# A change to a kernel

A Trainium2 kernel in Tile. Each change is traced through the code before it is run; then its result is given, and at the end why.

## The kernel

This version passes the check below.

~~~python
from contextlib import ExitStack
import concourse.bass as bass
import concourse.tile as tile
from concourse import mybir
from concourse._compat import with_exitstack
from concourse.bass import ts
from concourse.masks import make_identity
F32 = mybir.dt.float32
BF16 = mybir.dt.bfloat16
AF = mybir.ActivationFunctionType
ALU = mybir.AluOpType
AX = mybir.AxisListType
P = 128
GROUP = 512
BPG = GROUP // P
BAND = 8
QBLK = 16
EPS = 1e-5
SIXTH = 1.0 / 6.0
@with_exitstack
def preln_xpos_retention_fp4_ffn_kernel(
    ctx: ExitStack,
    tc: tile.TileContext,
    x: bass.AP,
    w_q: bass.AP,
    w_k: bass.AP,
    w_v: bass.AP,
    w_gate: bass.AP,
    w_up: bass.AP,
    w_down: bass.AP,
    rope: bass.AP,
    decay: bass.AP,
    out: bass.AP,
):
    nc = tc.nc
    B, L, H = x.shape
    F = w_gate.shape[0]
    HC = H // P
    NB = L // P
    NG = L // GROUP
    FH = F // 2
    FC = -(-F // P)
    WR = 88
    WC = F // WR
    cpool = ctx.enter_context(tc.tile_pool(name="consts", bufs=1))
    act_p = ctx.enter_context(tc.tile_pool(name="acts", bufs=4))
    prob_p = ctx.enter_context(tc.tile_pool(name="probs", bufs=2))
    ffn_p = ctx.enter_context(tc.tile_pool(name="ffn", bufs=2))
    small = ctx.enter_context(tc.tile_pool(name="small", bufs=4))
    ps_s = ctx.enter_context(tc.tile_pool(name="ps_s", bufs=2, space=bass.MemoryType.PSUM))
    ps_t = ctx.enter_context(tc.tile_pool(name="ps_t", bufs=2, space=bass.MemoryType.PSUM))
    ps_m = ctx.enter_context(tc.tile_pool(name="ps_m", bufs=2, space=bass.MemoryType.PSUM))
    x_tiles = {}
    def load_x(b, g):
        if b >= B:
            return
        t = act_p.tile([P, BPG, H], F32, tag="x", bufs=5, name=f"x_{b}_{g}")
        nc.sync.dma_start(
            t, x[b, g * GROUP : (g + 1) * GROUP, :].rearrange("(c p) d -> p c d", p=P)
        )
        x_tiles[b, g] = t
    load_x(0, 0)
    ident = cpool.tile([P, P], F32, name="ident")
    make_identity(nc, ident)
    neg_half = cpool.tile([P, BPG], F32, name="neg_half")
    nc.gpsimd.memset(neg_half, -0.5)
    w_pair = {}
    for name, src in (("q", w_q), ("k", w_k)):
        raw = prob_p.tile([P, L], F32, tag="p", name=f"w{name}_raw")[:, : HC * H]
        raw = raw.rearrange("p (c d) -> p c d", c=HC)
        nc.sync.dma_start(raw, src.rearrange("(c p) d -> p c d", p=P))
        t = cpool.tile([P, HC, 2, H // 2], F32, name=f"w{name}_pair")
        for half in range(2):
            nc.vector.tensor_copy(t[:, :, half, :], raw[:, :, half::2])
        w_pair[name] = t
    wv_sb = cpool.tile([P, HC, H], F32, name="wv_sb")
    nc.sync.dma_start(wv_sb, w_v.rearrange("(c p) d -> p c d", p=P))
    rope_sb = cpool.tile([P, 4, L], F32, name="rope_sb")
    for g in range(NG):
        nc.sync.dma_start(
            rope_sb[:, :, ts(g, GROUP)],
            rope[:, :, g * GROUP : (g + 1) * GROUP].rearrange("t p l -> p t l"),
        )
        if g + 1 < NG:
            load_x(0, g + 1)
    decay_sb = cpool.tile([P, 2 * BAND + 1, P], F32, name="decay_sb")
    nc.sync.dma_start(decay_sb, decay)
    wg_t = cpool.tile([P, HC, F], F32, name="wg_t")
    wu_t = cpool.tile([P, HC, F], F32, name="wu_t")
    wd_t = cpool.tile([P, FC, H], F32, name="wd_t")
    def layernorm_scale(mv, n, name):
        r = small.tile([P, BPG], F32, tag="rstd", name=f"rstd_{name}")
        nc.vector.tensor_scalar(r[:, :n], mv[:, :n, 1], EPS, None, ALU.add)
        nc.gpsimd.tensor_tensor(r[:, :n], r[:, :n], neg_half[:, :n], ALU.pow)
        return r
    def fp4(t, rows, n, name):
        nb = n // QBLK
        v = t[:rows, :n]
        v3 = v.rearrange("p (k e) -> p k e", e=QBLK)
        amax = small.tile([P, F // QBLK], F32, tag="amax", bufs=2, name=f"amax_{name}")[:rows, :nb]
        y = small.tile([P, F // QBLK], F32, tag="sixth", bufs=2, name=f"sixth_{name}")[:rows, :nb]
        res = small.tile([P, F // QBLK], F32, tag="res", bufs=2, name=f"res_{name}")[:rows, :nb]
        scale = small.tile([P, F // QBLK], F32, tag="scale", name=f"scale_{name}")[:rows, :nb]
        inv = small.tile([P, F // QBLK], F32, tag="inv", bufs=2, name=f"inv_{name}")[:rows, :nb]
        nc.vector.tensor_reduce(amax, v3, AX.X, ALU.max, apply_absolute_value=True)
        nc.vector.tensor_scalar(y, amax, SIXTH, None, ALU.mult)
        nc.vector.scalar_tensor_tensor(res, y, -4.0, amax, ALU.mult, ALU.add)
        nc.vector.scalar_tensor_tensor(res, y, -2.0, res, ALU.mult, ALU.add)
        nc.vector.scalar_tensor_tensor(scale, res, SIXTH, y, ALU.mult, ALU.add)
        nc.vector.tensor_scalar(scale, scale, 1e-12, None, ALU.max)
        nc.vector.reciprocal(inv, scale)
        nc.gpsimd.tensor_tensor(
            v3, v3, inv.unsqueeze(2).broadcast_to([rows, nb, QBLK]), ALU.mult
        )
        mag = ffn_p.tile([P, F], F32, tag="mag", name=f"mag_{name}")[:rows, :n]
        sgn = ffn_p.tile([P, F], BF16, tag="sgn", name=f"sgn_{name}")[:rows, :n]
        lo = ffn_p.tile([P, F], BF16, tag="lo", name=f"lo_{name}")[:rows, :n]
        hi = ffn_p.tile([P, F], BF16, tag="hi", name=f"hi_{name}")[:rows, :n]
        nc.scalar.activation(mag, v, AF.Abs)
        nc.scalar.activation(sgn, v, AF.Sign)
        nc.vector.tensor_scalar(hi, mag, 5.0, 2.0, ALU.is_gt, ALU.mult)
        for mid in (3.5, 2.5):
            nc.vector.scalar_tensor_tensor(hi, mag, mid, hi, ALU.is_gt, ALU.add)
        nc.vector.tensor_scalar(lo, mag, 1.75, None, ALU.is_gt)
        for mid in (1.25, 0.75, 0.25):
            nc.vector.scalar_tensor_tensor(lo, mag, mid, lo, ALU.is_gt, ALU.add)
        nc.vector.scalar_tensor_tensor(hi, lo, 0.5, hi, ALU.mult, ALU.add)
        nc.gpsimd.tensor_tensor(hi, hi, sgn, ALU.mult)
        nc.gpsimd.tensor_tensor(
            v3,
            hi.rearrange("p (k e) -> p k e", e=QBLK),
            scale.unsqueeze(2).broadcast_to([rows, nb, QBLK]),
            ALU.mult,
        )
    def ffn_weights():
        for name, src, dst in (("g", w_gate, wg_t), ("u", w_up, wu_t)):
            raw = prob_p.tile([P, L], F32, tag="p", name=f"w{name}_rows")
            nc.sync.dma_start(
                raw[:WR, : WC * H].rearrange("p (c k) -> p c k", c=WC),
                src.rearrange("(c p) k -> p c k", p=WR),
            )
            for c2 in range(WC // 2):
                fp4(raw[:, c2 * 2 * H : (c2 + 1) * 2 * H], WR, 2 * H, f"w{name}{c2}")
                pt = ps_t.tile([P, 512], F32, tag="t", name=f"pt_w{name}{c2}")
                for kc in range(HC):
                    for j in range(2):
                        nc.tensor.transpose(
                            pt[:, (kc * 2 + j) * WR : (kc * 2 + j + 1) * WR],
                            raw[:WR, (c2 * 2 + j) * H + kc * P : (c2 * 2 + j) * H + (kc + 1) * P],
                            ident[:WR, :WR],
                        )
                nc.scalar.copy(
                    dst[:, :, c2 * 2 * WR : (c2 + 1) * 2 * WR],
                    pt[:, : HC * 2 * WR].rearrange("p (k r) -> p k r", k=HC),
                )
        raw = prob_p.tile([P, L], F32, tag="p", name="wd_rows")
        nc.sync.dma_start(
            raw[:, : HC * F].rearrange("p (c k) -> p c k", c=HC),
            w_down.rearrange("(c p) k -> p c k", p=P),
        )
        for c in range(HC):
            fp4(raw[:, c * F : (c + 1) * F], P, F, f"wd{c}")
        for fc in range(FC):
            w = min(P, F - fc * P)
            pt = ps_t.tile([P, 512], F32, tag="t", name=f"pt_wd{fc}")
            for c in range(HC):
                nc.tensor.transpose(
                    pt[:w, ts(c, P)], raw[:, c * F + fc * P : c * F + fc * P + w], ident
                )
            nc.scalar.copy(wd_t[:w, fc, :], pt[:w, :H])
    qt, kt, vt = {}, {}, {}
    def project(b, g):
        xt = x_tiles[b, g]
        mv = small.tile([P, BPG, 2], F32, tag="mv4", bufs=2, name=f"mv_{b}_{g}")
        for c in range(BPG):
            st = small.tile([P, 6], F32, tag="st", name=f"st_{b}_{g}_{c}")
            nc.vector.bn_stats(st, xt[:, c, :])
            nc.vector.bn_aggr(mv[:, c, :], st)
        rstd = layernorm_scale(mv, BPG, f"a{b}_{g}")
        xn_t = act_p.tile([P, HC, GROUP], F32, tag="xn_t", bufs=2, name=f"xnt_{b}_{g}")
        for c2 in range(BPG // 2):
            pt = ps_t.tile([P, HC, 2, P], F32, tag="t", name=f"pt_x_{b}_{g}_{c2}")
            for j in range(2):
                c = c2 * 2 + j
                xn = ffn_p.tile([P, H], F32, tag="xn", bufs=1, name=f"xn_{b}_{g}_{c}")
                nc.vector.tensor_scalar(
                    xn, xt[:, c, :], mv[:, c, 0:1], rstd[:, c : c + 1], ALU.subtract, ALU.mult
                )
                for hc in range(HC):
                    nc.tensor.transpose(pt[:, hc, j, :], xn[:, ts(hc, P)], ident)
            nc.scalar.copy(
                xn_t[:, :, c2 * 2 * P : (c2 + 1) * 2 * P], pt.rearrange("p h j t -> p h (j t)")
            )
        for name, dst, row in (("q", qt, 0), ("k", kt, 2)):
            cos = rope_sb[:, row, ts(g, GROUP)]
            sin = rope_sb[:, row + 1, ts(g, GROUP)]
            pp = ps_s.tile([P, 2, GROUP], F32, tag="s", name=f"pp_{name}_{b}_{g}")
            for half in range(2):
                for hc in range(HC):
                    nc.tensor.matmul(
                        pp[:, half, :],
                        w_pair[name][:, hc, half, :],
                        xn_t[:, hc, :],
                        start=(hc == 0),
                        stop=(hc == HC - 1),
                    )
            t = act_p.tile([P, 2, GROUP], F32, tag=f"{name}t", name=f"{name}t_{b}_{g}")
            for half, (op, other) in enumerate(((ALU.subtract, 1), (ALU.add, 0))):
                rot = act_p.tile([P, GROUP], F32, tag="rot", bufs=2, name=f"rot_{name}{half}_{b}_{g}")
                nc.vector.tensor_tensor(t[:, half, :], pp[:, half, :], cos, ALU.mult)
                nc.vector.tensor_tensor(rot, pp[:, other, :], sin, ALU.mult)
                nc.gpsimd.tensor_tensor(t[:, half, :], t[:, half, :], rot, op)
            dst[b, g] = t
        v = act_p.tile([P, BPG, H], F32, tag="vt", name=f"v_{b}_{g}")
        for c2 in range(BPG // 2):
            pv = ps_m.tile([P, 2, H], F32, tag="m", name=f"pv_{b}_{g}_{c2}")
            for j in range(2):
                for hc in range(HC):
                    nc.tensor.matmul(
                        pv[:, j, :],
                        xn_t[:, hc, ts(c2 * 2 + j, P)],
                        wv_sb[:, hc, :],
                        start=(hc == 0),
                        stop=(hc == HC - 1),
                    )
            nc.scalar.copy(v[:, c2 * 2 : (c2 + 1) * 2, :], pv)
        vt[b, g] = v
    prob = {}
    def scores(n):
        b, i = divmod(n, NB)
        q = qt[b, i // BPG]
        pss = []
        m2 = small.tile([P, 2], F32, tag="m2", name=f"m2_{n}")
        for half in range(2):
            ps = ps_s.tile([P, 2, GROUP], F32, tag="s", name=f"s_{n}_{half}")
            for dc in range(2):
                for j in range(2):
                    nc.tensor.matmul(
                        ps[:, j, :],
                        q[:, dc, ts(i % BPG, P)],
                        kt[b, half * 2 + j][:, dc, :],
                        start=(dc == 0),
                        stop=(dc == 1),
                    )
            nc.vector.tensor_reduce(m2[:, half : half + 1], ps, AX.XY, ALU.max)
            pss.append(ps)
        nmax = small.tile([P, 1], F32, tag="nmax", name=f"nmax_{n}")
        nc.vector.tensor_reduce(nmax, m2, AX.X, ALU.max, negate=True)
        pr = prob_p.tile([P, L], F32, tag="p", name=f"p_{n}")
        sums = small.tile([P, 2], F32, tag="sums", name=f"sums_{n}")
        for half in range(2):
            nc.scalar.activation(
                pr[:, half * 2 * GROUP : (half + 1) * 2 * GROUP],
                pss[half].rearrange("p j k -> p (j k)"),
                AF.Exp,
                bias=nmax,
                accum_out=sums[:, half : half + 1],
            )
        prob[n] = (pr, sums)
    mid = {}
    def attend(n):
        b, i = divmod(n, NB)
        pr, sums = prob.pop(n)
        lo, hi = max(0, i - BAND), min(NB - 1, i + BAND)
        po = ps_m.tile([P, H], F32, tag="m", name=f"o_{n}")
        for j0 in range(lo, hi + 1, 4):
            w = min(4, hi + 1 - j0)
            pt = ps_t.tile([P, 4, P], F32, tag="t", name=f"pt_p_{n}_{j0}")
            for j in range(w):
                nc.tensor.transpose(pt[:, j, :], pr[:, ts(j0 + j, P)], ident)
            p_t = prob_p.tile([P, 4, P], F32, tag="p_t", bufs=4, name=f"p_t_{n}_{j0}")
            d0 = j0 - i + BAND
            nc.vector.tensor_tensor(p_t[:, :w, :], pt[:, :w, :], decay_sb[:, d0 : d0 + w, :], ALU.mult)
            for j in range(w):
                k = j0 + j
                nc.tensor.matmul(
                    po,
                    p_t[:, j, :],
                    vt[b, k // BPG][:, k % BPG, :],
                    start=(k == lo),
                    stop=(k == hi),
                )
        rs = small.tile([P, 1], F32, tag="rs", name=f"rs_{n}")
        nc.vector.tensor_tensor(rs, sums[:, 0:1], sums[:, 1:2], ALU.add)
        nc.vector.reciprocal(rs, rs)
        x1 = ffn_p.tile([P, H], F32, tag="x1", bufs=4, name=f"x1_{n}")
        nc.vector.scalar_tensor_tensor(
            x1, po, rs, x_tiles[b, i // BPG][:, i % BPG, :], ALU.mult, ALU.add
        )
        st = small.tile([P, 6], F32, tag="st", name=f"st2_{n}")
        mv = small.tile([P, 1, 2], F32, tag="mv1", bufs=2, name=f"mv2_{n}")
        nc.vector.bn_stats(st, x1)
        nc.vector.bn_aggr(mv[:, 0, :], st)
        rstd = layernorm_scale(mv, 1, f"f{n}")
        xq = ffn_p.tile([P, H], F32, tag="xq", name=f"xq_{n}")
        nc.vector.tensor_scalar(xq, x1, mv[:, 0, 0:1], rstd[:, 0:1], ALU.subtract, ALU.mult)
        fp4(xq, P, H, f"x{n}")
        mid[n] = (x1, xq)
    hid = {}
    def gate_up(n):
        x1, xq = mid.pop(n)
        pt = ps_t.tile([P, HC, P], F32, tag="t", name=f"pt_xq_{n}")
        for hc in range(HC):
            nc.tensor.transpose(pt[:, hc, :], xq[:, ts(hc, P)], ident)
        xq_t = ffn_p.tile([P, HC, P], F32, tag="xq_t", name=f"xq_t_{n}")
        nc.scalar.copy(xq_t, pt)
        sl = ffn_p.tile([P, F], F32, tag="silu", bufs=1, name=f"silu_{n}")
        h = ffn_p.tile([P, F], F32, tag="h", name=f"h_{n}")
        for half in range(2):
            cols = ts(half, FH)
            for w, last in ((wg_t, False), (wu_t, True)):
                pm = ps_m.tile([P, FH], F32, tag="m", name=f"gu_{n}_{half}_{int(last)}")
                for hc in range(HC):
                    nc.tensor.matmul(
                        pm, xq_t[:, hc, :], w[:, hc, cols], start=(hc == 0), stop=(hc == HC - 1)
                    )
                if last:
                    nc.vector.tensor_tensor(h[:, cols], pm, sl[:, cols], ALU.mult)
                else:
                    nc.scalar.activation(sl[:, cols], pm, AF.Silu)
        fp4(h, P, F, f"h{n}")
        hid[n] = (x1, h)
    def down(n):
        b, i = divmod(n, NB)
        x1, h = hid.pop(n)
        h_t = ffn_p.tile([P, FC, P], F32, tag="h_t", bufs=1, name=f"h_t_{n}")
        for f0 in range(0, FC, 4):
            nf = min(4, FC - f0)
            pt = ps_t.tile([P, 4, P], F32, tag="t", name=f"pt_h_{n}_{f0}")
            full = 0
            for j in range(nf):
                w = min(P, F - (f0 + j) * P)
                full += w == P
                nc.tensor.transpose(
                    pt[:w, j, :], h[:, (f0 + j) * P : (f0 + j) * P + w], ident
                )
            nc.scalar.copy(h_t[:, f0 : f0 + full, :], pt[:, :full, :])
            if full < nf:
                w = F - (FC - 1) * P
                nc.scalar.copy(h_t[:w, FC - 1, :], pt[:w, nf - 1, :])
        pd = ps_m.tile([P, H], F32, tag="m", name=f"d_{n}")
        for fc in range(FC):
            w = min(P, F - fc * P)
            nc.tensor.matmul(pd, h_t[:w, fc, :], wd_t[:w, fc, :], start=(fc == 0), stop=(fc == FC - 1))
        o = ffn_p.tile([P, H], F32, tag="o", name=f"out_{n}")
        nc.vector.tensor_tensor(o, pd, x1, ALU.add)
        nc.sync.dma_start(out[b, ts(i, P), :], o)
    total = B * NB
    for n in range(total + 3):
        b, i = divmod(n, NB)
        first = n < total and i == 0
        if first:
            if n >= 1:
                attend(n - 1)
            for g in range(NG):
                project(b, g)
            load_x(b + 1, 0)
        if n < total:
            scores(n)
        if n == 0:
            ffn_weights()
        if not first and 0 <= n - 1 < total:
            attend(n - 1)
            bp, ip = divmod(n - 1, NB)
            if ip % BPG == BPG - 1 and ip // BPG + 1 < NG:
                load_x(bp + 1, ip // BPG + 1)
        if 0 <= n - 2 < total:
            gate_up(n - 2)
        if 0 <= n - 3 < total:
            down(n - 3)
def _rope_tables(np, L, D):
    f4 = np.float32
    half = D // 2
    at = np.arange(L, dtype=f4)
    base = ((np.arange(0, D, 2, dtype=f4) + f4(0.4 * D)) / f4(1.4 * D)).astype(np.float64)
    power = (at / f4(512.0)).astype(np.float64)
    scale = (base[:, None] ** power[None, :]).astype(f4)
    expo = (np.arange(half, dtype=f4) / f4(half)).astype(np.float64)
    inv_freq = f4(1.0) / (10000.0**expo).astype(f4)
    angle = (inv_freq[:, None] * at[None, :]).astype(np.float64)
    cos, sin = np.cos(angle).astype(f4), np.sin(angle).astype(f4)
    inverse = f4(1.0) / scale
    return np.ascontiguousarray(np.stack([cos * scale, sin * scale, cos * inverse, sin * inverse]))
def _decay_blocks(np):
    at = np.arange(P)
    away = np.arange(-BAND, BAND + 1) * P
    d = np.abs(away[None, :, None] + at[:, None, None] - at[None, None, :])
    return (np.float64(np.float32(0.9)) ** d).astype(np.float32)
_INS = [
    "L0_attn_X", "L0_attn_W_Q", "L0_attn_W_K", "L0_attn_W_V",
    "L0_ffn_w_gate", "L0_ffn_w_up", "L0_ffn_w_down",
]
def kernel(**inputs):
    import numpy as _np
    import concourse.bacc as _bacc
    from concourse.bass_utils import run_bass_kernel_spmd as _run
    nc = _bacc.Bacc("TRN2", target_bir_lowering=False, num_devices=1)
    given = {name: _np.ascontiguousarray(inputs[name]) for name in _INS}
    shape = given["L0_attn_X"].shape
    given["rope"] = _rope_tables(_np, shape[1], shape[2])
    given["decay"] = _decay_blocks(_np)
    arrays, args = {}, []
    for name, a in given.items():
        arrays[f"in_{name}_dram"] = a
        args.append(
            nc.dram_tensor(f"in_{name}_dram", a.shape, mybir.dt.from_np(a.dtype), kind="ExternalInput").ap()
        )
    args.append(nc.dram_tensor("out_0_dram", shape, F32, kind="ExternalOutput").ap())
    with tile.TileContext(nc) as tc:
        preln_xpos_retention_fp4_ffn_kernel(tc, *args)
    r = _run(nc, [arrays], core_ids=[0])
    return r.results[0]["out_0_dram"]
~~~

## The check

Each version is built for the chip and then run in the instruction-level simulator with its race detector on. The run must end, and the outputs must be finite and agree with the reference within bounds. A version can fail by a data race, a semaphore race, a deadlock, NaN or inf, wrong values, a read of memory that it has not written, or a refusal by the build. The simulator fills memory that was never written with NaN and refuses most reads of bytes that still belong to an earlier tile. Tile gives a tile its slot at its first write; tiles of one tag take their slots in the order in which the code first writes them, while other ready work may be reordered; a deadlock over slots is found when the kernel is built. The race detector takes semaphore waits and drains, with what follows from them, as order. Queue order serves between TensorE's matmuls and transposes, except in the row-tile case below; on another engine it does not order a compute instruction's write after an earlier compute instruction's read, whatever the distance. It also counts as data races, when nothing orders them, two engines on one PSUM bank and 32-partition quadrant, reads included; two matmuls from different row tiles of one tiling mode into one bank and quadrant; and two Pool instructions in which different Q7 cores both read or both write the same 16 partitions, the cores being counted from each operand's start partition. A wait on an engine's compute instruction covers its earlier compute instructions. Most reads of SBUF or PSUM bytes last written under another tensor's name are refused, padding included.

## Change 1, to the kernel above

~~~diff
--- before.py
+++ after.py
@@ -93,7 +93,7 @@
         nc.vector.tensor_scalar(r[:, :n], mv[:, :n, 1], EPS, None, ALU.add)
         nc.gpsimd.tensor_tensor(r[:, :n], r[:, :n], neg_half[:, :n], ALU.pow)
         return r
-    def fp4(t, rows, n, name):
+    def fp4_normalize(t, rows, n, name):
         nb = n // QBLK
         v = t[:rows, :n]
         v3 = v.rearrange("p (k e) -> p k e", e=QBLK)
@@ -114,10 +114,14 @@
         )
         mag = ffn_p.tile([P, F], F32, tag="mag", name=f"mag_{name}")[:rows, :n]
         sgn = ffn_p.tile([P, F], BF16, tag="sgn", name=f"sgn_{name}")[:rows, :n]
-        lo = ffn_p.tile([P, F], BF16, tag="lo", name=f"lo_{name}")[:rows, :n]
-        hi = ffn_p.tile([P, F], BF16, tag="hi", name=f"hi_{name}")[:rows, :n]
         nc.scalar.activation(mag, v, AF.Abs)
         nc.scalar.activation(sgn, v, AF.Sign)
+        return v3, mag, sgn, scale, name
+    def fp4_round(v3, mag, sgn, scale, name):
+        rows, nb, _ = v3.shape
+        n = nb * QBLK
+        lo = ffn_p.tile([P, F], BF16, tag="lo", bufs=1, name=f"lo_{name}")[:rows, :n]
+        hi = ffn_p.tile([P, F], BF16, tag="hi", name=f"hi_{name}")[:rows, :n]
         nc.vector.tensor_scalar(hi, mag, 5.0, 2.0, ALU.is_gt, ALU.mult)
         for mid in (3.5, 2.5):
             nc.vector.scalar_tensor_tensor(hi, mag, mid, hi, ALU.is_gt, ALU.add)
@@ -140,7 +144,7 @@
                 src.rearrange("(c p) k -> p c k", p=WR),
             )
             for c2 in range(WC // 2):
-                fp4(raw[:, c2 * 2 * H : (c2 + 1) * 2 * H], WR, 2 * H, f"w{name}{c2}")
+                fp4_round(*fp4_normalize(raw[:, c2 * 2 * H : (c2 + 1) * 2 * H], WR, 2 * H, f"w{name}{c2}"))
                 pt = ps_t.tile([P, 512], F32, tag="t", name=f"pt_w{name}{c2}")
                 for kc in range(HC):
                     for j in range(2):
@@ -159,7 +163,7 @@
             w_down.rearrange("(c p) k -> p c k", p=P),
         )
         for c in range(HC):
-            fp4(raw[:, c * F : (c + 1) * F], P, F, f"wd{c}")
+            fp4_round(*fp4_normalize(raw[:, c * F : (c + 1) * F], P, F, f"wd{c}"))
         for fc in range(FC):
             w = min(P, F - fc * P)
             pt = ps_t.tile([P, 512], F32, tag="t", name=f"pt_wd{fc}")
@@ -225,7 +229,7 @@
                     )
             nc.scalar.copy(v[:, c2 * 2 : (c2 + 1) * 2, :], pv)
         vt[b, g] = v
-    prob = {}
+    raw_scores, prob = {}, {}
     def scores(n):
         b, i = divmod(n, NB)
         q = qt[b, i // BPG]
@@ -246,6 +250,9 @@
             pss.append(ps)
         nmax = small.tile([P, 1], F32, tag="nmax", name=f"nmax_{n}")
         nc.vector.tensor_reduce(nmax, m2, AX.X, ALU.max, negate=True)
+        raw_scores[n] = (pss, nmax)
+    def exponentials(n):
+        pss, nmax = raw_scores.pop(n)
         pr = prob_p.tile([P, L], F32, tag="p", name=f"p_{n}")
         sums = small.tile([P, 2], F32, tag="sums", name=f"sums_{n}")
         for half in range(2):
@@ -263,14 +270,22 @@
         pr, sums = prob.pop(n)
         lo, hi = max(0, i - BAND), min(NB - 1, i + BAND)
         po = ps_m.tile([P, H], F32, tag="m", name=f"o_{n}")
-        for j0 in range(lo, hi + 1, 4):
-            w = min(4, hi + 1 - j0)
+        def turned(j0, w):
             pt = ps_t.tile([P, 4, P], F32, tag="t", name=f"pt_p_{n}_{j0}")
             for j in range(w):
                 nc.tensor.transpose(pt[:, j, :], pr[:, ts(j0 + j, P)], ident)
             p_t = prob_p.tile([P, 4, P], F32, tag="p_t", bufs=4, name=f"p_t_{n}_{j0}")
             d0 = j0 - i + BAND
-            nc.vector.tensor_tensor(p_t[:, :w, :], pt[:, :w, :], decay_sb[:, d0 : d0 + w, :], ALU.mult)
+            nc.vector.tensor_tensor(
+                p_t[:, :w, :], pt[:, :w, :], decay_sb[:, d0 : d0 + w, :], ALU.mult
+            )
+            return p_t
+        chunks = [(j0, min(4, hi + 1 - j0)) for j0 in range(lo, hi + 1, 4)]
+        ahead = turned(*chunks[0])
+        for c, (j0, w) in enumerate(chunks):
+            p_t = ahead
+            if c + 1 < len(chunks):
+                ahead = turned(*chunks[c + 1])
             for j in range(w):
                 k = j0 + j
                 nc.tensor.matmul(
@@ -294,34 +309,39 @@
         rstd = layernorm_scale(mv, 1, f"f{n}")
         xq = ffn_p.tile([P, H], F32, tag="xq", name=f"xq_{n}")
         nc.vector.tensor_scalar(xq, x1, mv[:, 0, 0:1], rstd[:, 0:1], ALU.subtract, ALU.mult)
-        fp4(xq, P, H, f"x{n}")
         mid[n] = (x1, xq)
+        return fp4_normalize(xq, P, H, f"x{n}")
     hid = {}
-    def gate_up(n):
+    def turn_xq(n):
         x1, xq = mid.pop(n)
         pt = ps_t.tile([P, HC, P], F32, tag="t", name=f"pt_xq_{n}")
         for hc in range(HC):
             nc.tensor.transpose(pt[:, hc, :], xq[:, ts(hc, P)], ident)
-        xq_t = ffn_p.tile([P, HC, P], F32, tag="xq_t", name=f"xq_t_{n}")
+        xq_t = ffn_p.tile([P, HC, P], F32, tag="xq_t", bufs=1, name=f"xq_t_{n}")
         nc.scalar.copy(xq_t, pt)
-        sl = ffn_p.tile([P, F], F32, tag="silu", bufs=1, name=f"silu_{n}")
+        mid[n] = (x1, xq_t)
+    def gate_up(n):
+        x1, xq_t = mid.pop(n)
+        pss = []
+        for what, w in (("gate", wg_t), ("up", wu_t)):
+            ps = ps_s.tile([P, 2, GROUP], F32, tag="s", name=f"{what}_{n}")
+            for hc in range(HC):
+                for half in range(2):
+                    nc.tensor.matmul(
+                        ps[:, half, :FH],
+                        xq_t[:, hc, :],
+                        w[:, hc, ts(half, FH)],
+                        start=(hc == 0),
+                        stop=(hc == HC - 1),
+                    )
+            pss.append(ps[:, :, :FH])
+        sl = ffn_p.tile([P, 2, FH], F32, tag="silu", bufs=1, name=f"silu_{n}")
+        nc.scalar.activation(sl, pss[0], AF.Silu)
         h = ffn_p.tile([P, F], F32, tag="h", name=f"h_{n}")
-        for half in range(2):
-            cols = ts(half, FH)
-            for w, last in ((wg_t, False), (wu_t, True)):
-                pm = ps_m.tile([P, FH], F32, tag="m", name=f"gu_{n}_{half}_{int(last)}")
-                for hc in range(HC):
-                    nc.tensor.matmul(
-                        pm, xq_t[:, hc, :], w[:, hc, cols], start=(hc == 0), stop=(hc == HC - 1)
-                    )
-                if last:
-                    nc.vector.tensor_tensor(h[:, cols], pm, sl[:, cols], ALU.mult)
-                else:
-                    nc.scalar.activation(sl[:, cols], pm, AF.Silu)
-        fp4(h, P, F, f"h{n}")
+        nc.vector.tensor_tensor(h.rearrange("p (j f) -> p j f", j=2), pss[1], sl, ALU.mult)
         hid[n] = (x1, h)
-    def down(n):
-        b, i = divmod(n, NB)
+        return fp4_normalize(h, P, F, f"h{n}")
+    def turn_h(n):
         x1, h = hid.pop(n)
         h_t = ffn_p.tile([P, FC, P], F32, tag="h_t", bufs=1, name=f"h_t_{n}")
         for f0 in range(0, FC, 4):
@@ -338,36 +358,61 @@
             if full < nf:
                 w = F - (FC - 1) * P
                 nc.scalar.copy(h_t[:w, FC - 1, :], pt[:w, nf - 1, :])
+        hid[n] = (x1, h_t)
+    def down(n):
+        b, i = divmod(n, NB)
+        x1, h_t = hid.pop(n)
         pd = ps_m.tile([P, H], F32, tag="m", name=f"d_{n}")
         for fc in range(FC):
             w = min(P, F - fc * P)
-            nc.tensor.matmul(pd, h_t[:w, fc, :], wd_t[:w, fc, :], start=(fc == 0), stop=(fc == FC - 1))
+            nc.tensor.matmul(
+                pd, h_t[:w, fc, :], wd_t[:w, fc, :], start=(fc == 0), stop=(fc == FC - 1)
+            )
         o = ffn_p.tile([P, H], F32, tag="o", name=f"out_{n}")
         nc.vector.tensor_tensor(o, pd, x1, ALU.add)
         nc.sync.dma_start(out[b, ts(i, P), :], o)
     total = B * NB
+    def feed_forward(n, more, halves):
+        if 0 <= n - 2 < total:
+            halves.append(gate_up(n - 2))
+        more(1)
+        for half in halves:
+            if half is not None:
+                fp4_round(*half)
+        more(2)
+        if 0 <= n - 3 < total:
+            down(n - 3)
+        more(3)
+    def turn(n):
+        if 0 <= n - 2 < total:
+            turn_xq(n - 2)
+        if 0 <= n - 3 < total:
+            turn_h(n - 3)
     for n in range(total + 3):
         b, i = divmod(n, NB)
-        first = n < total and i == 0
-        if first:
-            if n >= 1:
-                attend(n - 1)
-            for g in range(NG):
-                project(b, g)
+        if n < total and i == 0:
+            turn(n)
+            halves = [attend(n - 1)] if n else []
+            project(b, 0)
+            feed_forward(n, lambda g: project(b, g), halves)
             load_x(b + 1, 0)
+            scores(n)
+            exponentials(n)
+            if n == 0:
+                ffn_weights()
+            continue
         if n < total:
             scores(n)
-        if n == 0:
-            ffn_weights()
-        if not first and 0 <= n - 1 < total:
-            attend(n - 1)
+        turn(n)
+        if n < total:
+            exponentials(n)
+        halves = []
+        if n - 1 < total:
+            halves.append(attend(n - 1))
             bp, ip = divmod(n - 1, NB)
             if ip % BPG == BPG - 1 and ip // BPG + 1 < NG:
                 load_x(bp + 1, ip // BPG + 1)
-        if 0 <= n - 2 < total:
-            gate_up(n - 2)
-        if 0 <= n - 3 < total:
-            down(n - 3)
+        feed_forward(n, lambda g: None, halves)
 def _rope_tables(np, L, D):
     f4 = np.float32
     half = D // 2
~~~

### Trace

1. The diff, hunk by hunk.
- `fp4` is split into `fp4_normalize` (amax, sixth, res, scale, inv, mag, sgn) and `fp4_round` (lo, hi, write-back to `v3`); tag `lo` goes to bufs=1.
- `ffn_weights` calls the two halves back to back.
- `scores` is split: `scores` leaves `(pss, nmax)` in `raw_scores`, and `exponentials` fills tag `p` and `sums`.
- `attend` turns one chunk ahead (tags `t`, `p_t`) and returns a normalized half.
- `gate_up` is split into `turn_xq` (tag `xq_t`, bufs=1) and `gate_up`, whose products move from tag `m` to tag `s`; `silu` becomes [P,2,FH].
- `down` is split into `turn_h` (tag `h_t`) and `down`.
- The main loop is reordered with `feed_forward` and `turn`; projections are interleaved at a batch start.

2. Sizes. The shapes are not printed, but `scores` uses `half * 2 + j` up to 3, so NG=4, L=2048 and NB=16. Two `dc` halves of 128 give H=256 and HC=2. The weight rows fit `raw` of 2048 with `WC * H`; F=704 fits (WC=8, FH=352, FC=6, last width 64). PSUM: tag `s` takes 2×4 KiB = 4 banks, `t` 2, `m` 2, which makes 8. No new tag is added, and `silu` keeps 2816 bytes. SBUF shrinks with `lo` and `xq_t`, so space closes.

3. The `fp4` split. Does `fp4_round` use a name that stayed behind? Its body uses `hi`, `mag`, `lo`, `sgn`, `v3`, `scale`, `rows`, `nb`, `n`, `name`. `rows, nb, _ = v3.shape` supplies 128 (or 88), n/16 and 16; `n = nb * QBLK` restores n. The returned tuple `v3, mag, sgn, scale, name` matches the five parameters in order. `inv` and `v` are needed only in the first half. The loop variable `mid` is local to `fp4_round` and does not clobber the dictionary.

4. Live tiles between the halves. In an ordinary trip n, `attend(n-1)` leaves mag_x, sgn_x, scale_x, then `gate_up(n-2)` leaves mag_h, sgn_h, scale_h: two live each, against bufs 2 (mag, sgn) and 4 (scale). Both are rounded in this trip before the next normalize. `inv`, `amax`, `sixth` and `res` are finished within the first half. With `lo` at one slot, lo_h is first written after the code's last read of lo_x in `scalar_tensor_tensor(hi, lo, 0.5, hi, ...)`, so it only waits. In `ffn_weights` each normalize is followed by its round.

5. Score banks. `scores(n)` takes both `s` slots. Can anything ask for `s` before `exponentials(n)` releases them? In the ordinary trip only `turn(n)` lies between, using `t`, `xq_t` and `h_t`. At a batch start `exponentials(n)` follows `scores(n)` directly. `gate_up` comes after the exponentials and takes two `s` tiles, read by the Silu and the multiply. At n=16 the order on `s` is project 0 (q, k), gate, up, project 1, 2, 3, scores; each pair is consumed before another needs its slots.

6. Tag `p`, two slots. At n=0 p_0 stays until `attend(0)`, and wg_rows, wu_rows, wd_rows follow one another through the other slot; then p_1. This is the order of the passing code: the exponentials still precede `ffn_weights`. For n=5, p_5 needs p_3's slot, whose last reader is `attend(3)` in trip 4. At n=16 `attend(15)` precedes `exponentials(16)`. Satisfied.

7. `attend` ahead. For i=0, lo=0, hi=8, so chunks (0,4), (4,4), (8,1). `turned(0,4)`, `turned(4,4)`, matmuls of chunk 0, `turned(8,1)`, matmuls of chunk 1, then of chunk 2. At most two `p_t` are live against four; each `pt` is consumed by its decay multiply at once. `p_t = ahead` is taken before `ahead` is replaced, so the right chunk feeds `vt[b, k // BPG]`. For i=8, j0=0 gives d0=0 and the last chunk j0=12 gives d0=12, ending at 16 of 17 blocks. `po` starts at k=lo and stops at k=hi; transposes in between target `t` banks and leave its bits alone.

8. The new `gate_up`. Does `start` for half 1 clear half 0's partial sums? The Trainium skill's PSUM page says that the clear covers one 2 KiB bank on the written quadrants; `ps[:, half, :FH]` with rows of 512 fp32 puts each half in its own bank. Four accumulation groups thus sit in four banks. The Silu reads `ps[:, :, :FH]`, 2×352 columns that were all written; columns 352 to 511 are never read. The multiply has one PSUM input (`pss[1]`) and one SBUF input (`sl`), and h viewed as j f takes the same column order as `ts(half, FH)`. ScalarE reads the gate banks while TensorE writes the up banks: distinct.

9. Pipeline of xq, h and x1. Trip n: `turn_xq(n-2)` pops `(x1, xq)` stored in trip n-1, after its round there; it stores `(x1, xq_t)`, which `gate_up(n-2)` pops in the same trip. `turn_h(n-3)` pops h from trip n-1, also rounded there; `down(n-3)` reads `h_t` in this trip. So `xq_t` and `h_t` have one live tile each. `x1` holds n-1, n-2, n-3: three of four. `h` and `xq` are turned before the next is written.

10. Batch start n=16, b=1. `attend(15)` reads vt and x of batch 0 before `project(1,0)` asks for vt, kt and qt slots (bufs 4). Groups 1, 2, 3 come from `more(1)`, `more(2)`, `more(3)`, all called, before `scores(16)`. `load_x(2,0)`, if there is one, reuses x_0_3, last read by `attend(15)`. x_1_1 to x_1_3 were loaded after trips with ip=3, 7, 11. At n=0 nothing is turned, and the four projections run in order.

11. Tail. n=total: attend(total-1), gate_up(total-2), down(total-3). n=total+1: `turn_xq(total-1)`, gate_up(total-1), down(total-2). n=total+2: `turn_h(total-1)`, down(total-1). Every pop has its entry, and guards cover the rest.

12. Ordering and deadlock. All new accesses go through named tiles, so Tile derives their waits, including Pool's write-back to `v3` after ScalarE's Abs and Sign. Steps 4 to 10 show that, in code order, each tag's new tile finds an older one whose readers all come earlier; no slot cycle can form.

13. Weighing. No fault was met. The riskiest new access is the gate and up products sharing the `s` banks with the scores; `exponentials(n)` before `feed_forward` closes it, with one bank per half. The forecast is that the version passes.

Verdict before the run: it passes the check (chance of passing: 92 in 100).

### Result

The version passed the check.

## Why change 1 passed

A near version was refused by the build:

~~~text
ValueError: Not enough space for pool "small" with 3.125 kb per partition, max_allocated=0 in MemoryType.SB. There was 2.1875 kb per partition left
  Pool allocated at kernel.py:49
  line 455, in kernel: preln_xpos_retention_fp4_ffn_kernel(tc, *args)
~~~

From that version to this one:

~~~diff
--- before.py
+++ after.py
@@ -318,5 +318,5 @@
         for hc in range(HC):
             nc.tensor.transpose(pt[:, hc, :], xq[:, ts(hc, P)], ident)
-        xq_t = ffn_p.tile([P, HC, P], F32, tag="xq_t", name=f"xq_t_{n}")
+        xq_t = ffn_p.tile([P, HC, P], F32, tag="xq_t", bufs=1, name=f"xq_t_{n}")
         nc.scalar.copy(xq_t, pt)
         mid[n] = (x1, xq_t)
@@ -344,5 +344,5 @@
     def turn_h(n):
         x1, h = hid.pop(n)
-        h_t = ffn_p.tile([P, FC, P], F32, tag="h_t", name=f"h_t_{n}")
+        h_t = ffn_p.tile([P, FC, P], F32, tag="h_t", bufs=1, name=f"h_t_{n}")
         for f0 in range(0, FC, 4):
             nf = min(4, FC - f0)
~~~

The closest risk is SBUF space, and single slots hold it. The near version differs in two lines: `tag="xq_t"` and `tag="h_t"` without `bufs=1`, so both take `ffn_p`'s two. Its build refused pool "small": 3.125 kb wanted, 2.1875 kb left, short by 0.9375 kb.

An extra `xq_t` slot is 2×128×4 = 1024 bytes, an extra `h_t` slot 6×128×4 = 3072 bytes, with F=704. Removing both leaves 6.1875 kb, 3.0625 kb spare. By that sum `xq_t` alone would give 3.1875 kb and `h_t` alone 5.1875 kb (not run). The kernel before the change already had `bufs=1` on `h_t`, so the second `h_t` slot was the near version's growth; the halved `lo` repaid only 1408 bytes.

The rule, from the message and the pool lines: each tag reserves its slots on every partition, and the pools must fit together. One slot is also safe in order: `turn_xq(n-2)` writes `xq_t` and `gate_up(n-2)` reads it in the same trip, as `turn_h(n-3)` and `down(n-3)` do for `h_t`. Score banks stay safe because `exponentials(n)` reads `pss` before `gate_up` takes tag `s`.

On a chip. No chip run of this version is shown, and a pass in the simulator leaves that open.

The trace in hindsight. Steps 2 and 9 decided it: space shrinks, and `xq_t` and `h_t` have one live tile each. Step 2's "SBUF shrinks with `lo` and `xq_t`" recounts to 1408 + 1024 = 2432 bytes less.

Step 2 inferred F=704, as no shape is printed. The near version's 3.125 kb agrees: with 32-byte padding the `small` tags sum to 3200 bytes for rows of 44 values padded to 192 bytes. Step 10 took a second batch for granted. The pass settles, for the tested shapes, the doubts over slot cycles on `p`, `s` and `lo`.

To carry over. When a stage is split so that a tile crosses between functions, check for each such tag whether its slot count still fits SBUF and whether one slot suffices because writer and last reader stay in the same trip.
